# A change to a kernel

A Trainium2 kernel in raw Bass. Each change is traced through the code before it is run; then its result is given, and at the end why.

## The inputs

From the reference program:

~~~python
kernel_name = 'mk_gnn_preln_d2_gnn_r8_5d20ee'
~~~

The reference program's inputs, by name, type and shape:

~~~text
x: float32 [6250, 48]
src: int32 [200000]
dst: int32 [200000]
edge_attr_40: float32 [200000, 40]
edge_weight: float32 [200000]
node_type_119: int32 [6250]
node_vec: float32 [6250]
L0_gnn_Wq: float32 [4, 48, 48]
L0_gnn_gq: float32 [4, 48]
L0_gnn_bq: float32 [4, 48]
L0_gnn_Wk: float32 [4, 48, 48]
L0_gnn_gk: float32 [4, 48]
L0_gnn_bk: float32 [4, 48]
L0_gnn_Wm: float32 [4, 48, 48]
L0_gnn_Wu: float32 [4, 96, 48]
L0_gnn_go: float32 [4, 48]
L0_gnn_bo: float32 [4, 48]
L0_gnn_F1W: float32 [40, 48]
L0_gnn_F1b: float32 [48]
L0_gnn_F2W: float32 [48, 48]
L0_gnn_F2b: float32 [48]
L0_gnn_gn: float32 [48]
L0_gnn_bn: float32 [48]
L0_gnn_emb: float32 [119, 32]
L0_gnn_adapt: float32 [32, 32]
~~~

## The kernel

This version passes the check below. Parts that the changes do not touch are left out, as marked.

~~~python
from contextlib import ExitStack
import concourse.bass as bass
from concourse import mybir
F32, BF16, FP8, I32 = mybir.dt.float32, mybir.dt.bfloat16, mybir.dt.float8e4, mybir.dt.int32
ALU, ACT, AX = mybir.AluOpType, mybir.ActivationFunctionType, mybir.AxisListType
ds = bass.ds
N, E, H, RBF, L, G, NELEM = 6250, 200000, 48, 40, 4, 32, 119
CUT, KSTEP, ALPHA = 6.0, 5, 0.8
P = 128
NB = -(-N // P)
TAIL = N - (NB - 1) * P
NPAD = NB * P
# ... lines 13 to 18 left out
CELLS = NB * NB
GRID = CELLS * P
NOV = E // P
NX = NOV + CELLS
SPARE, ZERO = NX, NX + 1
XW = 49
F_SRC, F_DST, F_W, F_BS, F_BD, RW = XW, XW + 1, XW + 2, XW + 3, XW + 4, XW + 5
GC = 7
NG = NB // GC
# ... lines 28 to 32 left out
BIG = 1e30
HALF_PI = 1.5707963267948966
ENGINES = ("sync", "tensor", "vector", "scalar", "gpsimd")
def build(nc, x, src, dst, edge_attr_40, edge_weight, node_type_119, node_vec, Wq, gq, bq, Wk, gk, bk, Wm, Wu, go,
          bo, F1W, F1b, F2W, F2b, gn, bn, emb, adapt, out):
    REC = nc.dram_tensor("edge_records", (GRID + (NX + 2) * P, RW), F32)
# ... lines 39 to 49 stand in the diff
            return ctx.enter_context(nc.semaphore(name))
        order, turn, absorb = sem("order"), sem("turn"), sem("absorb")
        s_load, s_edges, s_pe, s_dve, s_rank, s_idx = (sem(n) for n in
            ("prep_load", "edge_loads", "prep_pe", "prep_dve", "rank_done", "slots_done"))
        s_asm = sem("records_assembled")
        s_scat = [sem(f"records_scattered_{k}") for k in range(10)]
# ... lines 56 to 61 stand in the diff
        gathered = Rows("cells_gathered", NG, "tensor")
        slotted = Rows("slots_filled", 3, "tensor")
        max_gathered = Rows("maxima_gathered", 1, "tensor")
        summed = Rows("cells_summed", NG, "tensor")
        dve_link = Rows("dve_link", NG, "vector")
        multiplied = Rows("scores_multiplied", NG, "vector")
# ... lines 68 to 113 left out
        adj_taken = Rows("gate_adjacency_taken", NG, "scalar")
# ... lines 115 to 123 left out
        hots_stored = [Rows(f"gate_hots_stored_{g}", 32, "sync") for g in range(NG)]
# ... lines 125 to 134 left out
        def sb(stack, name, shape, dt=F32):
            return stack.enter_context(nc.sbuf_tensor(name, shape, dt))
        X = sb(ctx, "X", [P, NB, H])
        HN = sb(ctx, "HN", [P, NB, H])
# ... lines 139 to 148 left out
        ident = sb(ctx, "ident", [P, P])
# ... lines 150 to 163 left out
        n_extra = sb(ctx, "n_extra", [1, 1], I32)
        n_all = sb(ctx, "n_all", [1, 1], I32)
# ... lines 166 to 170 left out
        def bank(b, n=1):
            return psum[:, b * 512:(b + n) * 512]
        with scope() as st:
            src_i, dst_i = sb(st, "src_i", [EP, ET], I32), sb(st, "dst_i", [EP, ET], I32)
            tmp_i = sb(st, "tmp_i", [EP, ET], I32)
# ... lines 176 to 181 left out
            cell_i = sb(st, "cell_i", [NB, 2, NB], I32)
# ... lines 183 to 193 left out
            slot_i = sb(st, "slot_i", [EP, 4, NS], I32)
# ... lines 195 to 197 left out
        with scope() as st:
            z_row = sb(st, "z_row", [NELEM, NPAD], I32)
# ... lines 200 to 203 left out
        with scope() as st:
# ... lines 205 to 207 left out
                HT = sb(s2, "HT", [H, NPAD])
# ... lines 209 to 211 left out
                ze_tab = sb(s2, "ze_tab", [P, NB, 2 * G])
            with scope() as s2:
                rec = sb(s2, "rec", [P, GC, RW])
                td_row = sb(s2, "td_row", [P, 3, DW], BF16)
                ts_row = sb(s2, "ts_row", [P, 3, KW], BF16)
# ... lines 217 to 223 stand in the diff
                gate = sb(s2, "gate", [P, GC, H])
                cw = sb(s2, "cw", [P, 3, GC])
                val = sb(s2, "val", [P, GC, KW])
                xk = sb(s2, "xk", [P, GC, KW])
                runmax = sb(s2, "runmax", [P, P])
# ... lines 229 to 231 left out
                ES = sb(s2, "ES", [P, 2, 1])
                V1 = sb(s2, "V1", [P, 1, KW])
                pick = sb(s2, "pick", [1, 4], I32)
                copied = sb(s2, "copied", [P, RW])
            with scope() as s2:
# ... lines 237 to 243 stand in the diff
                src_g = sb(s2, "src_g", [P, GC, G])
                pairs = sb(s2, "pairs", [P, GC, G])
                pair_sum = sb(s2, "pair_sum", [P, GC])
                gates = sb(s2, "gates", [P, 2, GC, H])
                angle = sb(s2, "angle", [P, NB])
# ... lines 249 to 254 left out
                same = sb(s2, "same", [P, 2, GC, P], FP8)
# ... lines 256 to 258 left out
            with scope() as s2:
                hs_t = sb(s2, "hs_t", [P, 2, NG, GC, P], FP8)
                hd_t = sb(s2, "hd_t", [P, 2, NG, GC, P], FP8)
                hs = sb(s2, "hs", [P, 2, NG, GC, P], FP8)
# ... lines 263 to 275 left out
            with scope() as s2:
                bad = sb(s2, "bad", [NB, 4, NB])
                bad_i = sb(s2, "bad_i", [NB, 3, NB], I32)
                hi_hot = sb(s2, "hi_hot", [NB, NB, P], BF16)
                lo_hot = sb(s2, "lo_hot", [NB, NB, 32], BF16)
                lo_ids = sb(s2, "lo_ids", [NB, NB, 2, 32], BF16)
                list_f = sb(s2, "list_f", [P, 4, 32])
# ... lines 283 to 296 stand in the diff
            count = [0]
            def serial(steps, wait_last=False):
                for who, fn, inc in steps:
                    if who == name:
                        e.wait_ge(order, count[0])
                        fn(e).then_inc(order, inc)
                    count[0] += inc
            def barrier():
                for who in ENGINES:
                    if who == name:
                        e.wait_ge(order, count[0])
                        e.drain().then_inc(order, 1)
                    count[0] += 1
                e.wait_ge(order, count[0])
# ... lines 311 to 329 left out
            def in_turn(steps):
                off = 0
                for who, fn, inc in steps:
                    if who == name:
                        e.wait_ge(turn, e.snap(turns, min_val=1, max_val=1 << 29) + off)
                        e.sem_inc(absorb, 1)
                        fn(e).then_inc(turn, inc)
                    off += inc
                e.reg_add(turns, turns, off)
# ... lines 339 to 341 left out
            def sy(fn): return ("sync", fn, 16)
            def po(fn): return ("gpsimd", fn, 1)
            def v(fn): return ("vector", fn, 1)
            def a(fn): return ("scalar", fn, 1)
            def t(fn): return ("tensor", fn, 1)
            def many(fns):
                def run(e):
                    for f in fns:
                        last = f(e)
                    return last
                return run
            def bc(ap, shape):
                return ap.broadcast_to(shape)
            def load_all():
                flat = lambda w: w.rearrange("l h -> (l h)").partition_broadcast(P)
                vec = lambda w: w.partition_broadcast(P)
                col = lambda w: w.rearrange("(h o) -> h o", o=1)
                x_main = x[0:(NB - 1) * P, :].rearrange("(b p) h -> p b h", p=P)
                steps = [
                    v(lambda e: e.memset(X[:, :, :], 0.0)),
# ... lines 362 to 401 left out
            def count_cells():
# ... lines 403 to 427 left out
                if name == "vector":
                    e.tensor_scalar(iota_f[:, :], iota_f[:, :], 1.0, None, ALU.subtract).then_inc(s_hdve, 1)
                    e.wait_ge(s_hdve, 1)
                    for g in range(groups):
# ... lines 432 to 435 left out
                        e.tensor_tensor(one_bd[:, g % 2], iota49(HG), bd_f[:, c0:c0 + HG].unsqueeze(2).broadcast_to([EP, HG, NB]), ALU.is_equal).then_inc(s_hdve, 1)
# ... lines 437 to 473 left out
            def extra_count(held, most):
                e.wait_ge(order, count[0])
                e.sem_inc(absorb, 1)
                return e.value_load(held[0:1, 0:1], min_val=0, max_val=most)
            def fill_extra():
                barrier()
# ... lines 480 to 484 left out
                barrier()
            def place_edges():
# ... lines 487 to 578 left out
                barrier()
                serial([v(lambda e: e.tensor_scalar(iota_f[:, :], iota_f[:, :], 1.0, None, ALU.add))])
            def wide(ap, w=H):
                return ap.unsqueeze(2).broadcast_to([P, NB, w])
# ... lines 583 to 601 left out
            def split(parts, of, rest):
                return [
                    a(lambda e: e.copy(parts[0], of)),
                    v(lambda e: e.tensor_tensor(rest, of, parts[0], ALU.subtract)),
                    a(lambda e: e.copy(parts[1], rest)),
                    v(lambda e: e.tensor_tensor(parts[2], rest, parts[1], ALU.subtract)),
                ]
# ... lines 609 to 618 left out
            def per_block(to, width, products):
                fit = 512 // width
                steps = []
                for b0 in range(0, NB, 8 * fit):
                    n = min(8 * fit, NB - b0)
                    spot = lambda k: bank(k // fit)[:, (k % fit) * width:(k % fit + 1) * width]
# ... lines 625 to 687 left out
            def layer_update(l):
# ... lines 689 to 702 left out
                steps += [
# ... lines 704 to 707 left out
                    v(lambda e: e.tensor_tensor(W1[:, :, 0:H], W2[:, :, 0:H], HN[:, :, :], ALU.add)),
                    *normalise(HN[:, :, :], W1[:, :, 0:H], W2[:, :, 0:H], LP[:, 4, l, :], LP[:, 5, l, :]),
                ]
                serial(steps)
            def bd_of(bd, k, n=1):
                return slice(bd + k, bd + k + n) if isinstance(bd, int) else ds(bd, n)
            def build_one_hots(n, ohg):
                spots = bank(0, 2)
                where = lambda f: rec[:, 0:n, f:f + 1].broadcast_to([P, n, P])
                iotas = iota_f[:, :].unsqueeze(1).broadcast_to([P, n, P])
                flip = lambda of: t(many([lambda e, c=c: e.matmul(spots[:, c * P:(c + 1) * P], of[:, c, :], ident8[:, :], start=True, stop=True) for c in range(n)]))
                take = lambda k: a(lambda e: e.activation(ohg[:, k, 0:n, :], spots[:, 0:n * P].rearrange("p (c e) -> p c e", c=n), ACT.Copy, saturate=False))
                return [
                    v(lambda e: e.tensor_tensor(ohg[:, 2, 0:n, :], iotas, where(F_SRC), ALU.is_equal, saturate=False)),
                    v(lambda e: e.tensor_tensor(oh_d[:, 0:n, :], iotas, where(F_DST), ALU.is_equal, saturate=False)),
                    flip(ohg[:, 2, :, :]), take(0), flip(oh_d[:, :, :]), take(1),
                ]
            def gather(n, spot, hot, rows, width):
                return t(many([lambda e, c=c, k=k: e.matmul(spot(c), hot[:, c, :], rows(c, k)[:, 0:width], start=k == 0, stop=k == 2)
                               for c in range(n) for k in range(3)]))
            def stage_src(bs, w=KW):
                return v(lambda e: e.tensor_copy(ts_row[:, :, 0:w], TS[:, :, ds(bs, 1), 0:w].rearrange("p k o w -> p k (o w)")))
            def stage_dst(bd, w=DW):
                return v(lambda e: e.tensor_copy(td_row[:, :, 0:w], TD[:, :, ds(bd, 1), 0:w].rearrange("p k o w -> p k (o w)")))
            def dst_rows(bd):
                return (lambda c, k: TD[:, k, bd + c, :]) if isinstance(bd, int) else (lambda c, k: td_row[:, k, :])
            src_rows = lambda c, k: ts_row[:, k, :]
            def scatter(n, hots, vals, spot):
                return t(many([lambda e, c=c: e.matmul(spot, hots[:, c, :], vals[:, c, :], start=c == 0, stop=c == n - 1) for c in range(n)]))
# ... lines 737 to 740 left out
            def gate_values(n, ohg, bs, bd):
                both = range(0, n * P, 512)
                return [
                    t(many([lambda e, c=c: e.transpose(bank(0, 2)[0:RBF, c * P:(c + 1) * P], rec[:, c, 0:RBF], ident[:, :]) for c in range(n)])),
                    v(lambda e: e.tensor_copy(attrT[:, 0:n * P], bank(0, 2)[0:RBF, 0:n * P])),
                    t(many([lambda e, k=k: e.matmul(bank(0, 2)[0:H, k:min(k + 512, n * P)], F1[0:RBF, 0:H], attrT[:, k:min(k + 512, n * P)], start=True, stop=True)
                            for k in both])),
                    a(lambda e: e.activation(act1[:, 0:n * P], bank(0, 2)[0:H, 0:n * P], ACT.Silu, bias=F1B[:, 0:1])),
                    t(many([f for c in range(n) for f in (
                        lambda e, c=c: e.matmul(bank(5)[:, c * H:(c + 1) * H], act1[:, c * P:(c + 1) * P], F2[0:H, :], start=True, stop=False),
                        lambda e, c=c: e.matmul(bank(5)[:, c * H:(c + 1) * H], ones_row[:, :], F2B[:, :], start=False, stop=True))])),
                    gather(n, lambda c: d_spot(c)[:, 0:GW], ohg[:, 1], dst_rows(bd), GW),
                    gather(n, lambda c: q_spot(c)[:, 0:G], ohg[:, 0], src_rows, G),
                    a(lambda e: e.copy(src_e[:, 0:n, :], q_all(n, G))),
                    v(lambda e: e.tensor_tensor(src_e[:, 0:n, :], src_e[:, 0:n, :], d_all(n)[:, :, KW:GW], ALU.mult)),
                    v(lambda e: e.tensor_reduce(cw[:, 2, 0:n], src_e[:, 0:n, :], AX.X, ALU.add)),
                    v(lambda e: e.tensor_tensor(gate[:, 0:n, :], bank(5)[:, 0:n * H].rearrange("p (c h) -> p c h", h=H),
                                                cw[:, 2, 0:n].unsqueeze(2).broadcast_to([P, n, H]), ALU.add)),
# ... lines 759 to 764 left out
                    v(lambda e: e.tensor_tensor(val[:, 0:n, 0:H], gate[:, 0:n, :], cw[:, 0, 0:n].unsqueeze(2).broadcast_to([P, n, H]), ALU.mult)),
                    v(lambda e: e.tensor_copy(val[:, 0:n, H:KW], d_all(n)[:, :, H:KW])),
                    a(lambda e: e.copy(os32[:, 0:n, :], ohg[:, 2, 0:n, :])),
                    scatter(n, os32, val, bank(6)[:, 0:KW]),
                    v(lambda e: e.tensor_tensor(ACC[:, ds(bs, 1), :], ACC[:, ds(bs, 1), :], bank(6)[:, 0:KW].unsqueeze(1), ALU.add)),
                ]
            def degrees(n, bd):
                return [
# ... lines 773 to 786 stand in the diff
            def plain_chunk(j):
                in_turn([sy(lambda e: e.dma_start(rec[:, 0, :], rec_extra[ds(j, 1), :, :].rearrange("o p w -> (o p) w")))])
                in_turn_end()
            def listed_chunk(j):
                one = lambda k, most: e.value_load(pick[0:1, k:k + 1], min_val=0, max_val=most)
                in_turn([sy(lambda e: e.dma_start(pick[:, :], LIST[ds(j, 1), :]))])
                in_turn_end()
                b, c, to, of = one(0, NB - 1), one(1, NB - 1), one(2, SPARE), one(3, ZERO)
                in_turn([
                    sy(lambda e: e.dma_start(copied[:, :], rec_cells[ds(b, 1), :, ds(c, 1), :].rearrange("o p q w -> (o p q) w"))),
                    sy(lambda e: e.dma_start(rec_extra[ds(to, 1), :, :].rearrange("o p w -> (o p) w"), copied[:, :])),
                    sy(lambda e: e.dma_start(rec[:, 0, :], rec_extra[ds(of, 1), :, :].rearrange("o p w -> (o p) w"))),
                ])
                in_turn_end()
            def extra_chunks(body, held, most, take=plain_chunk):
                barrier()
                n = extra_count(held, most)
                with e.If(n > 0):
                    with e.Fori(0, n) as j:
                        take(j)
                        bs = e.value_load(rec[0:1, 0, F_BS:F_BS + 1].bitcast(I32), min_val=0, max_val=NB - 1)
                        bd = e.value_load(rec[0:1, 0, F_BD:F_BD + 1].bitcast(I32), min_val=0, max_val=NB - 1)
                        in_turn([(who, lambda e: e.drain(), 1) for who in ENGINES])
                        in_turn(body(bs, bd))
                    in_turn_end()
                barrier()
            def gate_row(b, p, now=True, then=True):
                sl = lambda r: slice(r, r + 1) if isinstance(r, int) else ds(r, 1)
# ... lines 815 to 817 left out
                cols = lambda k: slice(of(k) * GC, (of(k) + 1) * GC)
                wide_a, wide_b, wide_c = bank(0, 2), bank(2, 2), bank(4, 2)
# ... lines 820 to 831 left out
                def stages(plan):
                    for g in range(NG):
                        for lag, fn in plan:
                            if now if g - lag >= 0 else then:
                                fn(g - lag)
                if name == "sync":
                    if now:
                        of_row(recs_loaded, 16, back=1)
                        of_row(hidden, NG, back=2)
                        e.dma_start(recs_g[:, p, :, :].rearrange("p c w -> p (c w)"),
                                    rec_rows[sl(b), :, :].rearrange("o p w -> (o p) w")).then_inc(recs_loaded.sem, 16)
                    if then:
                        for g in range(NG):
                            of_row(dst_taken, g + 1, back=1)
# ... lines 846 to 852 stand in the diff
                                    slots_g[:, :, :, :].rearrange("p f c k -> p (f c k)")).then_inc(slots_stored.sem, 16)
                if name == "tensor":
                    def flip_attr(k):
                        until_row(recs_loaded, k, 16)
                        until(activated, k - 1)
                        for c in range(GC):
                            last = e.transpose(wide_a[0:RBF, c * P:(c + 1) * P], recs_g[:, par(k), of(k) * GC + c, 0:RBF], ident[:, :])
                        last.then_inc(attr_flipped.sem, 1)
                    def flip_src(k):
                        until(hot_src, k)
                        until(same_taken, k - 1)
                        for c in range(GC):
                            last = e.matmul(wide_b[:, c * P:(c + 1) * P], hots[:, of(k), 2, c, :], ident8[:, :], start=True, stop=True)
# ... lines 866 to 877 left out
                    def make_adj(k):
                        until(src_taken, k)
                        for c in range(GC):
                            last = e.matmul(wide_b[:, c * P:(c + 1) * P], hots[:, of(k), 2, c, :], hots_dst[:, of(k), c, :], start=True, stop=True)
                        last.then_inc(adj_made.sem, 1)
                    def make_same(k):
                        until(adj_taken, k)
                        for c in range(GC):
                            last = e.matmul(wide_b[:, c * P:(c + 1) * P], hots[:, of(k), 0, c, :], hots[:, of(k), 0, c, :], start=True, stop=True)
# ... lines 887 to 902 left out
                    def look_up(k):
                        until_row(table_staged, k)
                        if now or k + 1 < 0:
# ... lines 906 to 923 left out
                if name == "vector":
# ... lines 925 to 927 left out
                    def make_hot(k):
# ... lines 929 to 931 left out
                        e.tensor_tensor(hots[:, of(k), 2, :, :], iota_f[:, :].unsqueeze(1).broadcast_to([P, GC, P]),
                                        recs_g[:, par(k), cols(k), F_SRC:F_SRC + 1].broadcast_to([P, GC, P]), ALU.is_equal, saturate=False).then_inc(hot_src.sem, 1)
                        e.tensor_tensor(hots_dst[:, of(k), :, :], iota_f[:, :].unsqueeze(1).broadcast_to([P, GC, P]),
                                        recs_g[:, par(k), cols(k), F_DST:F_DST + 1].broadcast_to([P, GC, P]), ALU.is_equal, saturate=False).then_inc(hot_dst.sem, 1)
# ... lines 936 to 950 left out
                    def make_values(k):
# ... lines 952 to 954 left out
                        e.tensor_reduce(pair_sum[:, :], pairs[:, :, :], AX.X, ALU.add).then_inc(pair_added.sem, 1)
# ... lines 956 to 958 left out
                        e.tensor_tensor(gates[:, 0, :, :], mlp, pair_sum[:, :].unsqueeze(2).broadcast_to([P, GC, H]), ALU.add).then_inc(mlp_taken.sem, 1)
# ... lines 960 to 964 left out
                        e.tensor_tensor(vals_g[:, of(k), :, 0:H], gates[:, 1, :, :], cutoff[:, par(k), cols(k)].unsqueeze(2).broadcast_to([P, GC, H]), ALU.mult).then_inc(valued.sem, 1)
                    def take_same(k):
                        until(same_made, k)
                        until(ranked, k - 2)
                        e.tensor_tensor(same[:, buf(k), :, :], wide_b[:, 0:GC * P].rearrange("p (c e) -> p c e", c=GC),
                                        before_e[:, :].unsqueeze(1).broadcast_to([P, GC, P]), ALU.mult, saturate=False).then_inc(same_taken.sem, 1)
                    def take_ranks(k):
                        if of(k) == NG - 1:
# ... lines 973 to 976 left out
                            slot = iota_f[:, 0:KS].unsqueeze(1).broadcast_to([P, NB, KS])
                            e.tensor_tensor(slots_g[:, 0], slot, counted[:, 0:NB].unsqueeze(2).broadcast_to([P, NB, KS]), ALU.is_equal)
                            e.tensor_scalar(crowded[:, sl(b - 1), :], counted[:, NB:2 * NB].unsqueeze(1), float(KS + 1), None, ALU.is_gt)
                            e.tensor_tensor(slots_g[:, 1], slot, counted[:, NB:2 * NB].unsqueeze(2).broadcast_to([P, NB, KS]), ALU.is_ge).then_inc(slots_made.sem, 1)
                    def add_row(k):
                        if of(k) == NG - 1:
                            until(scattered, k)
                            e.tensor_reduce(sum_g[:, :], total.rearrange("p (k w) -> p w k", k=3), AX.X, ALU.add).then_inc(row_added.sem, 1)
                            of_row(row_added, 1, back=1)
                            e.tensor_tensor(ACC[:, sl(b - 1), :], ACC[:, sl(b - 1), :], sum_g[:, :].unsqueeze(1), ALU.add)
                    stages([(0, angles), (2, take_same), (1, take_attr), (4, take_ranks), (3, make_values), (0, make_hot), (5, add_row), (1, cut)])
                if name == "scalar":
# ... lines 989 to 992 left out
                    def take_hot(j, flipped, taken, at):
                        def take(k):
                            until(flipped, k)
                            of_row(hots_stored[of(k)], 32, back=1 - k // NG)
                            e.activation(hots[:, of(k), j, :, :], at[:, 0:GC * P].rearrange("p (c e) -> p c e", c=GC), ACT.Copy, saturate=False).then_inc(taken.sem, 1)
# ... lines 998 to 1000 left out
                        until(looked_up, k - 2)
                        e.activation(act_t[0:H, buf(k), :], wide_a[0:H, 0:GC * P], ACT.Silu, bias=F1B[:, 0:1]).then_inc(activated.sem, 1)
                    def copy_src(k):
                        until(looked_up, k)
                        until(pair_made, k - 1)
# ... lines 1006 to 1012 stand in the diff
                        e.copy(vals3_g[:, of(k), :, 0, :], vals_g[:, of(k), :, :]).then_inc(first_part.sem, 1)
                    def second(k):
                        until(first_rest, k)
                        e.copy(vals3_g[:, of(k), :, 1, :], vals_g[:, of(k), :, :]).then_inc(second_part.sem, 1)
                    stages([(3, copy_src), (1, take_hot(0, src_flipped, src_taken, wide_b)), (1, activate), (3, first),
                            (1, take_hot(1, dst_flipped, dst_taken, wide_c)), (3, second), (1, take_adj), (0, wave_of)])
                if name == "gpsimd":
                    def stage_table(k):
                        if of(k) == 0:
                            of_row(looked_up, NG, back=2)
                            e.tensor_copy(table_g[:, p, :, :], TS[:, :, sl(b), 0:G].rearrange("p k o w -> p k (o w)")).then_inc(table_staged.sem, 1)
                    def rest(k):
                        until(first_part, k)
                        e.tensor_tensor(vals_g[:, of(k), :, :], vals_g[:, of(k), :, :], vals3_g[:, of(k), :, 0, :], ALU.subtract).then_inc(first_rest.sem, 1)
                    def third(k):
                        until(second_part, k)
                        e.tensor_tensor(vals3_g[:, of(k), :, 2, :], vals_g[:, of(k), :, :], vals3_g[:, of(k), :, 1, :], ALU.subtract).then_inc(third_part.sem, 1)
                    stages([(0, stage_table), (3, rest), (3, third)])
                if now:
                    e.reg_add(row, row, 1)
            def gate_pass():
                serial([v(lambda e: e.memset(act_t[:, :, :], 1.0)), v(lambda e: e.memset(attr_t[:, :, :], 1.0)),
                        v(lambda e: e.tensor_scalar(before_e[:, :], iota_f[:, :], 1.0, part_f[:, 0:1], ALU.subtract, ALU.is_gt))])
                barrier()
                gate_row(0, 0, then=False)
# ... lines 1038 to 1040 left out
                gate_row(NB, 1, now=False)
                if name == "sync":
                    for g in range(NG):
                        of_row(hots_stored[g], 32, back=1)
# ... lines 1045 to 1047 left out
                extra_chunks(lambda bs, bd: [stage_src(bs, G), stage_dst(bd, GW), *build_one_hots(1, oh[:, 0]), *degrees(1, bd), *gate_values(1, oh[:, 0], bs, bd)],
                             n_all, NX, listed_chunk)
            def list_extra():
                barrier()
                is_bad, before, spot, spare = (bad[:, k] for k in range(4))
                spot_i, hi_i, lo_i = (bad_i[:, k] for k in range(3))
                place, early, to, of = (list_f[:, k] for k in range(4))
                at = lambda ap, n: ap.unsqueeze(2).broadcast_to([NB, NB, n])
                count_to = lambda n: iota_f[0:NB, 0:n].unsqueeze(1).broadcast_to([NB, NB, n])
                serial([
                    t(many([lambda e, b=b: e.matmul(bank(0)[0:NB, b:b + 1], crowded[:, b, :], ones16[:, :], start=True, stop=True) for b in range(NB)])),
                    v(lambda e: e.tensor_scalar(is_bad, bank(0)[0:NB, 0:NB], 0.5, None, ALU.is_gt)),
                    v(lambda e: e.tensor_tensor_scan(before, is_bad, is_bad, 0.0, ALU.add, ALU.bypass)),
                    v(lambda e: e.tensor_scalar(spare, iota_f[0:NB, 0:NB], 1.0, part_f[0:NB, 0:1], ALU.subtract, ALU.is_gt)),
                    t(lambda e: e.matmul(bank(1)[0:NB, 0:1], spare, before[:, NB - 1:NB], start=True, stop=True)),
                    t(lambda e: e.matmul(bank(2)[0:1, 0:1], ones_f[0:NB, 0:1], before[:, NB - 1:NB], start=True, stop=True)),
                    v(lambda e: e.tensor_scalar(n_all[0:1, 0:1], bank(2)[0:1, 0:1], extra_f[0:1, 0:1], None, ALU.add)),
                    v(lambda e: e.tensor_scalar(spot, before, bank(1)[0:NB, 0:1], extra_f[0:NB, 0:1], ALU.add, ALU.add)),
                    v(lambda e: e.tensor_tensor(spot, spot, is_bad, ALU.mult)),
                    v(lambda e: e.tensor_scalar(spot_i, spot, 1.0, None, ALU.subtract)),
# ... lines 1068 to 1071 left out
                    v(lambda e: e.tensor_scalar(spare, iota_f[0:NB, 0:NB], 1.0, None, ALU.subtract)),
                    v(lambda e: e.tensor_tensor(hi_hot[:, :, :], count_to(P), at(is_bad, P), ALU.is_equal)),
                    v(lambda e: e.tensor_tensor(lo_hot[:, :, :], count_to(32), at(before, 32), ALU.is_equal)),
# ... lines 1075 to 1138 left out
            def attention_row(b, p, rows=range(4), ahead=True):
                sl = lambda r: slice(r, r + 1) if isinstance(r, int) else ds(r, 1)
# ... lines 1141 to 1273 left out
                if name == "vector":
# ... lines 1275 to 1285 left out
                    def score_cells(g):
                        if 0 in rows:
                            e.wait_ge(multiplied.sem, nth(multiplied, g + 1))
                            e.tensor_reduce(score[:, p, cols(g), 0], xks[:, 1], AX.X, ALU.add).then_inc(scored.sem, 1)
                    def cut_scores(h, back=0):
# ... lines 1291 to 1296 left out
                        e.tensor_tensor(score[:, w, part, 1], score[:, w, part, 0], score_high[:, w, part, 0], ALU.subtract).then_inc(score_rest.sem, 1)
                        e.wait_ge(score_rest.sem, nth(score_rest, h + 1, back))
                        e.sem_inc(absorb, 1)
                        e.tensor_tensor(score[:, w, part, 2], score[:, w, part, 1], score_high[:, w, part, 1], ALU.subtract).then_inc(sliced.sem, 1)
                    def add_slots(i, back):
                        if back in rows:
# ... lines 1303 to 1305 left out
                            e.tensor_reduce(slot_sum[:, 3 * GC * KS * i:3 * GC * KS * i + n], bank(6)[:, 0:3 * n].rearrange("p (s j) -> p s j", j=3),
                                            AX.X, ALU.add).then_inc(slots_added.sem, 1)
                    def take_max(back):
                        if back in rows:
                            e.wait_ge(slots_added.sem, nth(slots_added, 3, back))
                            e.sem_inc(absorb, 1)
                            e.tensor_reduce(top[:, 3:4], slot_sum[:, :], AX.X, ALU.max).then_inc(topped.sem, 1)
                            e.wait_ge(topped.sem, nth(topped, 1, back))
                            e.sem_inc(absorb, 1)
                            e.tensor_tensor(top[:, 0:1], top[:, 3:4], SMAX[:, sl(b - back)], ALU.max).then_inc(topped.sem, 1)
                    def fold_max(back):
                        if back in rows:
                            e.wait_ge(max_gathered.sem, nth(max_gathered, 1, back))
                            e.sem_inc(absorb, 1)
                            e.tensor_reduce(edge_top[:, 0, :], bank(6)[:, 0:3 * NB].rearrange("p (c k) -> p c k", k=3), AX.X, ALU.add).then_inc(folded.sem, 1)
                    def add_row(back):
                        if back in rows:
# ... lines 1323 to 1326 left out
                            e.tensor_reduce(row_sum[:, :], bank(7)[:, 0:3 * KW].rearrange("p (k w) -> p w k", k=3), AX.X, ALU.add).then_inc(added.sem, 1)
# ... lines 1328 to 1354 left out
                if name == "scalar":
                    def carry(g):
                        if 0 in rows:
# ... lines 1358 to 1361 left out
                            e.copy(carry_h[:, p, cols(g), 0:H], Dall(g)[:, :, KW:DW]).then_inc(carried.sem, 1)
# ... lines 1363 to 1394 left out
                if name == "gpsimd":
                    def stage_next():
                        if ahead:
                            e.wait_ge(gathered.sem, nth(gathered, NG, 1))
                            e.sem_inc(absorb, 1)
                            e.tensor_copy(ts2[:, q, :, :], TS[:, :, sl(b + 1), :].rearrange("p k o w -> p k (o w)")).then_inc(staged.sem, 1)
                    def place(i, back=0):
# ... lines 1402 to 1411 left out
                        e.tensor_tensor(placed_s[:, trio(i), :, :], slots[:, w, 0, trio(i), :].unsqueeze(3).broadcast_to([P, n, KS, 3]),
                                        score_high[:, w, trio(i), :].unsqueeze(2).broadcast_to([P, n, KS, 3]), ALU.mult).then_inc(placed.sem, 1)
                    def less(g, back):
                        if back in rows:
                            e.wait_ge(scaled.sem, nth(scaled, g + 1, back))
                            e.sem_inc(absorb, 1)
                            e.tensor_tensor(vals[:, cols(g), 1, :], vals[:, cols(g), 0, :], val_high[:, cols(g), 0, :], ALU.subtract).then_inc(less_high.sem, 1)
                    def finish(g, back):
                        if back in rows:
                            e.wait_ge(less_high.sem, nth(less_high, g + 1, back))
                            e.sem_inc(absorb, 1)
                            e.tensor_tensor(vals[:, cols(g), 2, :], vals[:, cols(g), 1, :], val_high[:, cols(g), 1, :], ALU.subtract).then_inc(weighted.sem, 1)
                    def part_top(back):
# ... lines 1425 to 1428 left out
                        e.tensor_tensor(top[:, 1:2], top[:, 0:1], top_high[:, 0:1], ALU.subtract).then_inc(parted.sem, 1)
# ... lines 1430 to 1432 left out
                        e.tensor_tensor(top[:, 2:3], top[:, 1:2], top_high[:, 1:2], ALU.subtract).then_inc(parted.sem, 1)
                    def bound(back):
# ... lines 1435 to 1438 left out
                        e.tensor_tensor(edge_top[:, 1, :], score[:, par(back), :, 0], edge_top[:, 0, :], ALU.subtract).then_inc(bounded.sem, 1)
# ... lines 1440 to 1444 left out
                    def keep_row(back):
                        if back in rows:
                            e.wait_ge(added.sem, nth(added, 1, back))
                            e.sem_inc(absorb, 1)
                            e.tensor_tensor(ACC[:, sl(b - back), :], ACC[:, sl(b - back), :], row_sum[:, :].unsqueeze(1), ALU.add).then_inc(row_kept.sem, 1)
# ... lines 1450 to 1473 left out
            def at_row(r):
                return slice(r, r + 1) if isinstance(r, int) else ds(r, 1)
# ... lines 1476 to 1481 left out
            def load_hots(r, to, part, done, groups=range(NG)):
                g0, g1 = groups[0], groups[-1] + 1
                e.dma_start(to[:, g0:g1].rearrange("p g c e -> p g (c e)").bitcast(F32),
                            OHD[at_row(r), g0:g1, :, part * GC * P // 4:(part + 1) * GC * P // 4].rearrange("o g p w -> p (o g) w")).then_inc(done, 16)
            def attention_pass():
                extra_chunks(extra_max, n_all, NX)
                serial([v(lambda e: e.memset(carry_h[:, :, :, H:KW], 1.0))])
# ... lines 1489 to 1503 left out
                attention_row(NB - 2, 1)
                attention_row(NB - 1, 0, ahead=False)
                for j in range(3):
                    past_end[0] = j
                    attention_row(NB + j, 1 - j % 2, range(j + 1, 4), ahead=False)
                past_end[0] = 0
                extra_chunks(extra_sum, n_extra, NOV)
            def spread_setup():
                serial([
                    v(lambda e: e.tensor_tensor(X[:, :, :], X[:, :, :], HN[:, :, :], ALU.add)),
                    *normalise(HN[:, :, :], X[:, :, :], mm[:, :, :]),
                    v(lambda e: e.tensor_scalar(HN[:, :, :], HN[:, :, :], 0.0, None, ALU.max)),
# ... lines 1516 to 1541 stand in the diff
                        in_turn([(who, lambda e: e.drain(), 1) for who in ENGINES])
                        in_turn(spread_extra(bs, bd))
# ... lines 1544 to 1579 stand in the diff
                    sy(lambda e: e.dma_start(out[0:(NB - 1) * P, :].rearrange("(b p) h -> p b h", p=P), X[:, 0:NB - 1, :])),
                    sy(lambda e: e.dma_start(out[(NB - 1) * P:N, :], X[0:TAIL, NB - 1, :])),
                ])
            load_all()
            count_cells()
            fill_extra()
# ... lines 1586 to 1595 left out
            for k in range(KSTEP):
                spread_step(k)
            store()
            e.wait_ge(order, count[0])
# ... lines 1600 to 1604 left out
def kernel(x, src, dst, edge_attr_40, edge_weight, node_type_119, node_vec, L0_gnn_Wq, L0_gnn_gq, L0_gnn_bq, L0_gnn_Wk,
# ... lines 1606 to 1619 left out
    args = {name: nc.dram_tensor(f"in_{name}", a.shape, mybir.dt.from_np(a.dtype), kind="ExternalInput").ap()
            for name, a in arrays.items()}
    out = nc.dram_tensor("out", (N, H), F32, kind="ExternalOutput").ap()
# ... lines 1623 to 1625 left out
~~~

## The check

Each version is built for the chip and then run in the instruction-level simulator with its race detector on. The run must end, and the outputs must be finite and agree with the reference within bounds. A version can fail by a data race, a semaphore race, a deadlock, NaN or inf, wrong values, a read of memory that it has not written, or a refusal by the build. The simulator fills memory that was never written with NaN and refuses most reads of bytes that still belong to an earlier tile.

## Change 1, to the kernel above

~~~diff
--- before.py
+++ after.py
@@ -39,11 +39,10 @@
     OHD = nc.dram_tensor("one_hots", (NB, NG, P, 3 * GC * P // 4), F32)
     SLOT = nc.dram_tensor("slots_of_edges", (NB, P, 2 * NB * KS), BF16)
     LIST = nc.dram_tensor("extra_list", (P * 32, 4), I32)
-    ADJ = nc.dram_tensor("adjacency", (NB, P, NB * P), BF16)
+    ADJ = nc.dram_tensor("adjacency", (NG, P, NB, GC * P), FP8)
     rec_rows = REC[0:GRID, :].rearrange("(b p c) w -> b p (c w)", p=P, c=NB)
     rec_cells = REC[0:GRID, :].rearrange("(b p c) w -> b p c w", p=P, c=NB)
     rec_extra = REC[GRID:GRID + (NX + 2) * P, :].rearrange("(j p) w -> j p w", p=P)
-    adj_groups = ADJ[:, :, :].rearrange("b s e -> s b e")
     ctx = ExitStack()
     with ctx:
         def sem(name):
@@ -56,6 +55,7 @@
         s_hpe, s_hdve = sem("hist_pe"), sem("hist_dve")
         s_aload = [sem(f"adj_loaded_{k}") for k in range(2)]
         s_apes, s_afold = sem("adj_multiplied"), sem("adj_folded")
+        s_mixed, s_high, s_low, s_parts = (sem(n) for n in ("nodes_mixed", "node_high_parts", "node_low_parts", "node_parts_done"))
         class Rows:
             def __init__(self, name, each, owner):
                 self.sem, self.each, self.owner = sem(name), each, owner
@@ -217,7 +217,6 @@
                 oh = sb(s2, "oh", [P, NG, 3, GC, P], FP8)
                 oh_d = sb(s2, "oh_d", [P, GC, P], FP8)
                 os32 = sb(s2, "os32", [P, GC, P])
-                adj_out = sb(s2, "adj_out", [P, GC, P], BF16)
                 attrT = sb(s2, "attrT", [RBF, GC * P])
                 act1 = sb(s2, "act1", [H, GC * P])
                 src_e = sb(s2, "src_e", [P, GC, G])
@@ -237,7 +236,7 @@
                 recs_g = sb(s2, "recs_g", [P, 2, NB, RW])
                 hots = sb(s2, "hots", [P, NG, 3, GC, P], FP8)
                 hots_dst = sb(s2, "hots_dst", [P, NG, GC, P], FP8)
-                adjs = sb(s2, "adjs", [P, NG, GC, P], BF16)
+                adjs = sb(s2, "adjs", [P, NG, GC, P], FP8)
                 attr_t = sb(s2, "attr_t", [P, 2, GC * P])
                 act_t = sb(s2, "act_t", [P, 2, GC * P])
                 table_g = sb(s2, "table_g", [P, 2, 3, G], BF16)
@@ -283,14 +282,21 @@
                 list_i = sb(s2, "list_i", [P, 32, 4], I32)
                 list_n = sb(s2, "list_n", [P, 32], I32)
         with scope() as st:
-            AJ = sb(st, "AJ", [P, 2, NB, 4 * P], BF16)
+            AJ = sb(st, "AJ", [P, 2, NB, GC * P], FP8)
             dinv = sb(st, "dinv", [P, NB])
+            shrink = sb(st, "shrink", [P, NB])
+            own = sb(st, "own", [P, NB, H])
             g_f = sb(st, "g_f", [P, NB, H])
+            g_x = sb(st, "g_x", [P, NB, H])
             g_r = sb(st, "g_r", [P, NB, H])
-            g3 = sb(st, "g3", [P, NB, 3, H], BF16)
+            g3 = sb(st, "g3", [P, 2, NB, 3, H], BF16)
             mm = sb(st, "mm", [P, NB, H])
+            pick_l = sb(st, "pick_l", [P, 4], I32)
+            listed = sb(st, "listed", [P, 1])
+            count_l = sb(st, "count_l", [P, P])
+            count8_l = sb(st, "count8_l", [P, P], FP8)
             rec_l = sb(st, "rec_l", [P, RW])
-            ohs_l, ohd_l, ohsT_l = (sb(st, n, [P, P]) for n in ("ohs_l", "ohd_l", "ohsT_l"))
+            ohs_l, ohd_l = (sb(st, n, [P, P]) for n in ("ohs_l", "ohd_l"))
             val_l = sb(st, "val_l", [P, H])
         block = ctx.enter_context(nc.Block())
         def program(name, e):
@@ -773,14 +779,6 @@
                     t(many([lambda e, c=c: e.matmul(bank(7)[:, c:c + 1], oh_d[:, c, :], ones8[:, :], start=True, stop=True) for c in range(n)])),
                     v(lambda e: e.tensor_tensor(DEG[:, bd_of(bd, 0, n)], DEG[:, bd_of(bd, 0, n)], bank(7)[:, 0:n], ALU.add)),
                 ]
-            def adjacency(ohg, bs, g):
-                return [
-                    t(many([lambda e, c=c: e.matmul(bank(0, 2)[:, c * P:(c + 1) * P], ohg[:, 2, c, :], oh_d[:, c, :], start=True, stop=True) for c in range(GC)])),
-                    a(lambda e: e.copy(adj_out[:, :, :], bank(0, 2)[:, 0:GC * P].rearrange("p (c e) -> p c e", c=GC))),
-                    sy(lambda e: e.dma_start(ADJ[ds(bs, 1), :, g * GC * P:(g + 1) * GC * P].rearrange("o p w -> (o p) w"),
-                                             adj_out[:, :, :].rearrange("p c e -> p (c e)"))),
-                    sy(lambda e: e.dma_start(OHD[ds(bs, 1), g, :, :].rearrange("o p w -> (o p) w"), ohg.rearrange("p k c e -> p (k c e)").bitcast(F32))),
-                ]
             def load_rec(bs, g):
                 return sy(lambda e: e.dma_start(rec[:, :, :].rearrange("p c w -> p (c w)"),
                                                 rec_rows[ds(bs, 1), :, g * GC * RW:(g + 1) * GC * RW].rearrange("o p w -> (o p) w")))
@@ -846,7 +844,7 @@
                             e.dma_start(OHD[sl(b - 1), g, :, :].rearrange("o p w -> (o p) w"),
                                         hots[:, g].rearrange("p k c e -> p (k c e)").bitcast(F32)).then_inc(hots_stored[g].sem, 16)
                             of_row(adj_taken, g + 1, back=1)
-                            e.dma_start(ADJ[sl(b - 1), :, g * GC * P:(g + 1) * GC * P].rearrange("o p w -> (o p) w"),
+                            e.dma_start(ADJ[g, :, sl(b - 1), :].rearrange("p o w -> p (o w)"),
                                         adjs[:, g].rearrange("p c e -> p (c e)")).then_inc(hots_stored[g].sem, 16)
                         of_row(slots_made, 1, back=1)
                         e.dma_start(SLOT[sl(b - 1), :, :].rearrange("o p w -> (o p) w"),
@@ -1006,7 +1004,7 @@
                         e.copy(src_g[:, :, :], looked[:, :, GW:GW + G]).then_inc(src_copied.sem, 1)
                     def take_adj(k):
                         until(adj_made, k)
-                        e.copy(adjs[:, of(k), :, :], wide_b[:, 0:GC * P].rearrange("p (c e) -> p c e", c=GC)).then_inc(adj_taken.sem, 1)
+                        e.activation(adjs[:, of(k), :, :], wide_b[:, 0:GC * P].rearrange("p (c e) -> p c e", c=GC), ACT.Copy, saturate=False).then_inc(adj_taken.sem, 1)
                     def first(k):
                         until(valued, k)
                         until(scattered, k - NG)
@@ -1516,26 +1514,39 @@
                     a(lambda e: e.activation(STAT[:, 0, :], DEG[:, :], ACT.Sqrt)),
                     v(lambda e: e.reciprocal(dinv[:, :], STAT[:, 0, :])),
                     v(lambda e: e.tensor_tensor(g_f[:, :, :], HN[:, :, :], wide(dinv[:, :]), ALU.mult)),
+                    v(lambda e: e.tensor_scalar(shrink[:, :], dinv[:, :], 1.0 - ALPHA, None, ALU.mult)),
+                    v(lambda e: e.tensor_scalar(own[:, :, :], HN[:, :, :], ALPHA, None, ALU.mult)),
+                    v(lambda e: e.tensor_copy(g_x[:, :, :], g_f[:, :, :])),
+                    *split([g3[:, 0, :, j, :] for j in range(3)], g_f[:, :, :], g_r[:, :, :]),
                 ])
-            tiles = [(b, min(4, NB - b)) for b in range(0, NB, 4)]
+                if name == "sync":
+                    for n in range(2):
+                        load_adjacency(n)
+            TILES = KSTEP * NG
+            def load_adjacency(n):
+                if n >= 2:
+                    e.wait_ge(s_apes, n - 1)
+                e.dma_start(AJ[:, n % 2, :, :].rearrange("p b w -> p (b w)"), ADJ[n % NG].rearrange("p b w -> p (b w)")).then_inc(s_aload[n % 2], 16)
             def spread_extra(bs, bd):
                 hot = lambda to, f: v(lambda e: e.tensor_tensor(to[:, :], iota_f[:, :], rec_l[:, f:f + 1].broadcast_to([P, P]), ALU.is_equal))
                 return [
                     hot(ohs_l, F_SRC), hot(ohd_l, F_DST),
-                    t(lambda e: e.transpose(bank(4)[:, 0:P], ohs_l[:, :], ident[:, :])),
-                    a(lambda e: e.copy(ohsT_l[:, :], bank(4)[:, 0:P])),
+                    v(lambda e: e.tensor_scalar(listed[:, :], pick_l[:, 3:4], float(ZERO), -1.0, ALU.is_equal, ALU.mult)),
+                    t(lambda e: e.matmul(bank(4)[:, 0:P], ohs_l[:, :], ohd_l[:, :], start=True, stop=True)),
+                    a(lambda e: e.copy(count_l[:, :], bank(4)[:, 0:P])),
+                    a(lambda e: e.activation(count8_l[:, :], bank(4)[:, 0:P], ACT.Copy, saturate=False)),
+                    v(lambda e: e.scalar_tensor_tensor(count_l[:, :], count8_l[:, :], listed[:, 0:1], count_l[:, :], ALU.mult, ALU.add)),
                     v(lambda e: e.tensor_copy(val_l[:, :], g_f[:, ds(bs, 1), :].rearrange("p o h -> p (o h)"))),
-                    t(lambda e: e.matmul(bank(5)[:, 0:H], ohsT_l[:, :], val_l[:, :], start=True, stop=True)),
-                    a(lambda e: e.copy(val_l[:, :], bank(5)[:, 0:H])),
-                    t(lambda e: e.matmul(bank(6)[:, 0:H], ohd_l[:, :], val_l[:, :], start=True, stop=True)),
-                    v(lambda e: e.tensor_tensor(mm[:, ds(bd, 1), :], mm[:, ds(bd, 1), :], bank(6)[:, 0:H].unsqueeze(1), ALU.add)),
+                    t(lambda e: e.matmul(bank(5)[:, 0:H], count_l[:, :], val_l[:, :], start=True, stop=True)),
+                    v(lambda e: e.tensor_tensor(g_x[:, ds(bd, 1), :], g_x[:, ds(bd, 1), :], bank(5)[:, 0:H].unsqueeze(1), ALU.add)),
                 ]
             def spread_extra_chunks():
                 barrier()
-                n = extra_count(n_extra, NOV)
+                n = extra_count(n_all, NX)
                 with e.If(n > 0):
                     with e.Fori(0, n) as j:
-                        in_turn([sy(lambda e: e.dma_start(rec_l[:, :], rec_extra[ds(j, 1), :, :].rearrange("o p w -> (o p) w")))])
+                        in_turn([sy(lambda e: e.dma_start(rec_l[:, :], rec_extra[ds(j, 1), :, :].rearrange("o p w -> (o p) w"))),
+                                 sy(lambda e: e.dma_start(pick_l[:, :], LIST[ds(j, 1), :].rearrange("o k -> (o k)").partition_broadcast(P)))])
                         in_turn_end()
                         bs = e.value_load(rec_l[0:1, F_BS:F_BS + 1].bitcast(I32), min_val=0, max_val=NB - 1)
                         bd = e.value_load(rec_l[0:1, F_BD:F_BD + 1].bitcast(I32), min_val=0, max_val=NB - 1)
@@ -1544,36 +1555,49 @@
                     in_turn_end()
                 barrier()
             def spread_step(k):
-                serial(split([g3[:, :, j, :] for j in range(3)], g_f[:, :, :], g_r[:, :, :]))
-                barrier()
-                for i, (b0, nb) in enumerate(tiles):
-                    n = k * len(tiles) + i
+                spread_extra_chunks()
+                now, then = k % 2, (k + 1) % 2
+                for g in range(NG):
+                    n = k * NG + g
+                    of_tile = slice(g * GC, (g + 1) * GC)
+                    spots = bank(4 * (n % 2), 4)
+                    some = lambda ap: ap.unsqueeze(2).broadcast_to([P, GC, H])
                     if name == "sync":
-                        if n >= 2:
-                            e.wait_ge(s_apes, n - 1)
-                        e.dma_start(AJ[:, n % 2, :, 0:nb * P], adj_groups[:, :, b0 * P:(b0 + nb) * P]).then_inc(s_aload[n % 2], 16)
+                        if n + 2 < TILES:
+                            load_adjacency(n + 2)
                     if name == "tensor":
                         e.wait_ge(s_aload[n % 2], 16 * (n // 2 + 1))
                         if n >= 2:
                             e.wait_ge(s_afold, n - 1)
-                        for c in range(nb):
-                            spot = bank(2 * (n % 2), 2)[:, c * 256:c * 256 + 3 * H]
+                        for c in range(GC):
                             for bs in range(NB):
-                                last = e.matmul(spot, AJ[:, n % 2, bs, c * P:(c + 1) * P], g3[:, bs, :, :].rearrange("p k h -> p (k h)"),
-                                                start=bs == 0, stop=bs == NB - 1)
+                                last = e.matmul(spots[:, c * 256:c * 256 + 3 * H], AJ[:, n % 2, bs, c * P:(c + 1) * P],
+                                                g3[:, now, bs, :, :].rearrange("p k h -> p (k h)"), start=bs == 0, stop=bs == NB - 1)
                         last.then_inc(s_apes, 1)
                     if name == "vector":
+                        m, g_t, rest = mm[:, of_tile, :], g_f[:, of_tile, :], g_r[:, of_tile, :]
                         e.wait_ge(s_apes, n + 1)
-                        spots = bank(2 * (n % 2), 2).rearrange("p (c w) -> p c w", w=256)[:, 0:nb, 0:3 * H]
-                        e.tensor_reduce(mm[:, b0:b0 + nb, :], spots.rearrange("p c (k h) -> p c h k", k=3), AX.X, ALU.add).then_inc(s_afold, 1)
-                spread_extra_chunks()
-                serial([
-                    v(lambda e: e.tensor_tensor(mm[:, :, :], mm[:, :, :], g_f[:, :, :], ALU.add)),
-                    v(lambda e: e.tensor_tensor(mm[:, :, :], mm[:, :, :], wide(dinv[:, :]), ALU.mult)),
-                    v(lambda e: e.tensor_scalar(mm[:, :, :], mm[:, :, :], 1.0 - ALPHA, None, ALU.mult)),
-                    v(lambda e: e.scalar_tensor_tensor(mm[:, :, :], HN[:, :, :], ALPHA, mm[:, :, :], ALU.mult, ALU.add)),
-                    v(lambda e: e.tensor_tensor(g_f[:, :, :], mm[:, :, :], wide(dinv[:, :]), ALU.mult)),
-                ])
+                        e.tensor_reduce(m, spots.rearrange("p (c w) -> p c w", w=256)[:, 0:GC, 0:3 * H].rearrange("p c (k h) -> p c h k", k=3),
+                                        AX.X, ALU.add).then_inc(s_afold, 1)
+                        e.wait_ge(s_afold, n + 1)
+                        e.tensor_tensor(m, m, g_x[:, of_tile, :], ALU.add).then_inc(s_mixed, 1)
+                        e.wait_ge(s_mixed, 4 * n + 1)
+                        e.tensor_tensor(m, m, some(shrink[:, of_tile]), ALU.mult).then_inc(s_mixed, 1)
+                        e.wait_ge(s_mixed, 4 * n + 2)
+                        e.tensor_tensor(m, m, own[:, of_tile, :], ALU.add).then_inc(s_mixed, 1)
+                        e.wait_ge(s_mixed, 4 * n + 3)
+                        e.tensor_tensor(g_t, m, some(dinv[:, of_tile]), ALU.mult).then_inc(s_mixed, 1)
+                        if k + 1 < KSTEP:
+                            e.wait_ge(s_high, n + 1)
+                            e.tensor_tensor(rest, g_t, g3[:, then, of_tile, 0, :], ALU.subtract).then_inc(s_parts, 1)
+                            e.wait_ge(s_low, n + 1)
+                            e.tensor_tensor(g3[:, then, of_tile, 2, :], rest, g3[:, then, of_tile, 1, :], ALU.subtract)
+                    if name == "scalar" and k + 1 < KSTEP:
+                        e.wait_ge(s_mixed, 4 * n + 4)
+                        e.copy(g3[:, then, of_tile, 0, :], g_f[:, of_tile, :]).then_inc(s_high, 1)
+                        e.copy(g_x[:, of_tile, :], g_f[:, of_tile, :])
+                        e.wait_ge(s_parts, n + 1)
+                        e.copy(g3[:, then, of_tile, 1, :], g_r[:, of_tile, :]).then_inc(s_low, 1)
             def store():
                 serial([
                     v(lambda e: e.tensor_tensor(X[:, :, :], X[:, :, :], mm[:, :, :], ALU.add)),
~~~

### Trace

1. The hunks in order.
 - ADJ becomes `(NG, P, NB, GC * P)` FP8, and `adj_groups` goes.
 - Four semaphores are added: `s_mixed`, `s_high`, `s_low`, `s_parts`.
 - `adj_out` goes, and `adjs` becomes FP8.
 - In the spread scope, AJ becomes `[P, 2, NB, GC * P]` FP8 and `g3` gets two halves. `shrink`, `own`, `g_x`, `pick_l`, `listed`, `count_l` and `count8_l` are new, and `ohsT_l` goes.
 - The function `adjacency` goes.
 - The gate row's ADJ store has a new address, and `take_adj` writes FP8.
 - `spread_setup` computes `shrink`, `own`, `g_x` and the first split, then sync issues two AJ loads.
 - `spread_extra` corrects counts into `g_x` through banks 4 and 5, over `n_all` chunks.
 - `spread_step` runs 7 tiles on banks `4*(n%2)` to +3, and forms the next `g3` half tile by tile.

2. ADJ addresses. The store writes `ADJ[g, :, sl(b - 1), :]`, 896 FP8 per partition, from `adjs[:, g]` of 7×128. The load `ADJ[n % NG]` is P rows of 49×896 = 43904 bytes, as is one half of AJ. The matmul reads `AJ[:, n % 2, bs, c * P:(c + 1) * P]`, source on partitions and destination on columns, as `make_adj` produced it. Shapes and meaning agree. Sync waits for `of_row(hots_stored[g], 32, back=1)` at the end of the gate pass, so the last stores have landed before sync can issue a load.

3. Matmul operands. FP8 stationary with BF16 moving already occurs in `gather` (`hot` FP8, `rows` BF16). Output `c * 256` to `c * 256 + 144` for c = 0..6 ends at column 1680 of 2048, two groups per bank. The second group's `start` clears the bank's bits only after the first group's 49 matmuls are done. The Trainium skill's PSUM page says that bits, not data, are cleared, so the first sum stays. This closes.

4. Bank reuse. For n = 2 tensor waits `s_afold >= 1`, which tile 0's reduce raises; for n = 34 it waits for 33. Vector reads the four banks of n while tensor writes the other four. At a step boundary `spread_extra_chunks` opens with `barrier()`, whose drains end every read before banks 4 and 5 are used. No conflict.

5. AJ reuse inside the loop. Load 2 waits `s_apes >= 1`, so tile 0's matmuls are finished; load 34 waits for 33. Tensor waits `s_aload[n % 2] >= 16 * (n // 2 + 1)`: 16, 16, 32, and at n = 34, 288. Each semaphore has one load in flight. Closed.

6. The vector and scalar chain. At n = 0 vector waits 1, 2, 3 on `s_mixed` and writes `g_t` with the fourth increment. Scalar waits 4, then writes the high part and `g_x`. Vector waits `s_high >= 1` before `rest`, scalar waits `s_parts >= 1` before the second part, and vector waits `s_low >= 1` before the third. At n = 27 the numbers are 112, 28, 28, 28, and one engine raises each semaphore. Is the third part, written with no increment, seen by the next step? The barrier's `e.drain().then_inc(order, 1)` on vector closes that, and scalar's drain does the same for `g_x`. For k = 4, `mm` is complete because `s_mixed >= 4n + 3` is waited before the last multiply. The halves `now` and `then` differ, so tensor reads no half being written.

7. Extras. `count_l` is `ohs_l.T @ ohd_l`, source by destination. `listed` is -1 when `pick_l[:, 3:4]` equals ZERO, else 0, so a listed cell adds count minus its FP8 value and an overflow chunk adds the full count. Each engine change goes through `in_turn`. `pick_l` is loaded on all partitions before use, and `count8_l` is written before it is read. `g_x` starts as `g_f`, which keeps the self term. The algebra equals the old step: (sum + g)·dinv·0.2 + 0.8·HN.

8. Space. The scope grows by about 20 KiB: AJ loses 12544 bytes, `own` and `g_x` add 9408 each and `g3` adds 14112. The resident total cannot be formed, because lines 139 to 170 are left out.

9. The first two AJ loads. After the `serial([...])` in `spread_setup` stands `if name == "sync": for n in range(2): load_adjacency(n)`, and for n < 2 there is no wait. Does `serial` hold sync? Its body waits only under `if who == name`, and none of these steps is `sy`. The call carries no `wait_last`. So sync does not wait for this serial. The removed lines had `barrier()` before the first load, which did hold it.

10. How far back can sync run? The last printed point that stops all engines is the closing `barrier()` of `extra_chunks(extra_sum, ...)` in `attention_pass`. After that come `layer_update(l)`, whose printed steps are mostly vector work, and `spread_setup`. `layer_update` ends in `serial(steps)`, again without `wait_last`. Lines 1586 to 1595 hold the calls, and no barrier is visible there.

11. Does AJ lie on bytes still in use then? AJ is the first tensor of its scope, 2×49×896 = 87808 bytes, and that scope is a sibling of the one holding HT and the attention tensors, so it reuses their bytes. The printed tail of `layer_update` runs `tensor_tensor(W1[:, :, 0:H], W2[:, :, 0:H], HN...)` and `normalise(HN, W1, W2, ...)`. The allocations of W1 and W2 are left out. However, `spread_setup` calls `normalise(HN[:, :, :], X[:, :, :], mm[:, :, :])` with `mm` as scratch where `layer_update` gives W2, which fits W2 not being available in the spread scope. HT, of 25088 bytes, certainly sits in the sibling scope; whether the hidden steps of `layer_update` read it is not shown.

12. Consequence. Sync passes the attention barrier and issues two DMAs that write all of AJ while vector, tensor and scalar still work through `layer_update`. Nothing printed orders those writes after accesses to scoped working tensors. The skill's DMA page says that DMA engines do not wait on semaphores and any wait sits on the issuing sequencer; here there is none. If W1, W2 or HT lies under AJ, this is an unordered write against reads and writes, on every schedule a race detector sees.

13. Remaining places. The removed `adjacency` has no printed caller. `LIST[ds(j, 1), :]` broadcast reads 16 bytes per partition of rows that the list pass stores. `e.activation(... ACT.Copy, saturate=False)` to FP8 matches `take_hot`.

14. Weighing. Loop counts, banks and arithmetic close. The open place is the unguarded prefetch of AJ over a reused scope while the last layer update runs. It would be met first, as a data race, unless an unseen barrier or resident placement of the layer's work tensors prevents it. The space total is a lesser doubt. The forecast is a data race, with moderate confidence.

Verdict before the run: it fails with a data race (chance of passing: 37 in 100).

### Result

The version failed with a data race.

~~~text
RaceCondition: Single-core race (core 0)
WRITE(HT) without proper synchronization with prior op WRITE(AJ) that updates adj_loaded_0 to 16, but this WRITE only waited on adj_loaded_0 >= 0. The prior op is SDMA packets on HWDGE queue of SP (qSPDynamicHW) engines 0,1,2,3,4,5,6,7,8,9,10,11,12,13,14,15 (#2451 on engine 0).
Prior Instruction I-7946 :  SP DMACopy wait:S[order]>=1846 out=[dt.float8e4@AJ_set:[[87808, 128], [1, 43904]]] in=[dt.float8e4@adjacency_set:[[43904, 128], [1, 43904]]] queue=qSPDynamicHW mode=Copy oob_is_err=True cce_op=AluOpType.bypass single_packet=False ant_dge_precooked=True  update:S[adj_loaded_0]+=16
Current Instruction I-165951 : ACT TensorCopy wait:S[order]>=1850 out=[dt.float32@HT_set:[[6272, 48], [1, 2048]]] in=[dt.float32@psum_set:[[4096, 48], [1, 2048]]]  update:S[order]++1
~~~

## Trying a fix

Steps 9 to 12 found this fault. I-7946, sync's first AJ load, waited only for `order` 1846; I-165951, the ACT write of HT, waits for 1850 and is not ordered after the load. The repair must hold sync until every engine has left the sibling scope.

~~~diff
--- before.py
+++ after.py
@@ -1520,4 +1520,5 @@
                     *split([g3[:, 0, :, j, :] for j in range(3)], g_f[:, :, :], g_r[:, :, :]),
                 ])
+                barrier()
                 if name == "sync":
                     for n in range(2):
~~~

All five engines drain and sync waits for the full `order` count before either load, so every access to HT and its siblings is ordered before AJ is written. Every program executes the barrier, so `count[0]` stays equal, and no space is added. The prefetch, FP8 tiles and tile-by-tile chain remain. The remaining risk is a later fault that this race hid, in the `g_x` corrections or the new semaphore chain, whose counts close. Chance of passing: 85 in 100.

The patched version passed the check.

The run confirms that holding sync ahead of the two first loads ends the race; the patched version was not run on a chip. The patch cures the fault, with more order than needed: `barrier()` drains five engines where sync alone had to wait, and it holds the loads behind the serial of `spread_setup`. That overlap is given up. An `e.wait_ge(order, count[0])` on sync alone, in the barrier's place, is another mend, untested here; it spares the other engines the stop, but it too holds the loads behind that serial.

## Why change 1 failed

The rule that decides the case, from the code and the message: a write into reused bytes must wait for their last use, and a `serial` with no step of the issuing engine gives it no wait. Before the change, the `barrier()` in `spread_step` stood before the first load and held sync.

A chip would meet the fault too: the Trainium skill's DMA page says that DMA engines do not wait on semaphores and the wait sits on the issuing sequencer, so adjacency and `HT` bytes can overwrite each other (not run).

The trace in hindsight. The forecast was right, and the patched version's pass bears it out. Step 9 decided it, by showing that a `serial` with no sync step does not hold sync, and step 12 drew the unordered write. Step 10 rested on left-out lines for the absence of a barrier, and step 11 guessed at W1 and W2 and left open whether the layer update reads `HT`. The message settles the doubt: it names a write of `HT` itself that is not ordered after the first `AJ` load. Its space doubt is closed by the build having gone through to the simulator.

To carry over. When a load is moved ahead of a barrier into a scope that reuses bytes, check that the issuing engine itself waits for the last user of those bytes; a step list that names other engines does not hold it.
